# Reworked final normalisation and store stage: image 0 split between two engines around the inverse deviation, with new shift arithmetic and store hand-offs

A Trainium2 kernel in raw Bass, reviewed for correctness before it was run.

## The reference

~~~python
import numpy as np
import jax
import jax.numpy as jnp
def _softmax(x, axis=-1):
    return jax.nn.softmax(x, axis=axis)
def _gelu(x):
    return jax.nn.gelu(x, approximate=True)
def _silu(x):
    return jax.nn.silu(x)
def _sigmoid(x):
    return jax.nn.sigmoid(x)
def _layernorm(x, axis=-1, eps=1e-05):
    m = jnp.mean(x, axis=axis, keepdims=True)
    v = jnp.var(x, axis=axis, keepdims=True)
    return (x - m) / jnp.sqrt(v + eps)
def _scatter_add(tgt, idx, src, axis=0):
    return tgt.at[idx].add(src)
def _segment_sum(src, seg, n):
    return jax.ops.segment_sum(src, seg, n)
kernel_name = 'mk_conv_seq_d2_conv_nchw256_r2_9fb0ec'
def setup_inputs(seed: int=0):
    np.random.seed(seed)
    _w = jnp.asarray
    def _rec_inputs():
        import jax
        import jax.numpy as jnp
        _gk = jax.random.key(seed)
        x = 7.22e-05 + 1 * jax.random.normal(jax.random.fold_in(_gk, 1), (8, 128, 32, 32), jnp.float32)
        return x
    x = _rec_inputs()
    def _L0_conv_setup():
        import jax, jax.numpy as jnp
        import numpy as np
        C = 128
        C_BAR = C // 8
        key = jax.random.key(seed)
        ks = jax.random.split(key, 8)
        B, H, W = (8, 32, 32)
        s = lambda fan_in: 1.0 / np.sqrt(fan_in)
        x = jax.random.normal(ks[0], (B, C, H, W), dtype=jnp.float32)
        Wf = jax.random.normal(ks[1], (C_BAR, C), dtype=jnp.float32) * s(C)
        bf = jax.random.normal(ks[2], (C_BAR,), dtype=jnp.float32) * 0.01
        Wg = jax.random.normal(ks[3], (C_BAR, C), dtype=jnp.float32) * s(C)
        bg = jax.random.normal(ks[4], (C_BAR,), dtype=jnp.float32) * 0.01
        Wh = jax.random.normal(ks[5], (C, C), dtype=jnp.float32) * s(C)
        bh = jax.random.normal(ks[6], (C,), dtype=jnp.float32) * 0.01
        gamma = jnp.full((1,), 0.5, dtype=jnp.float32)
        return {'x': x, 'Wf': Wf, 'bf': bf, 'Wg': Wg, 'bg': bg, 'Wh': Wh, 'bh': bh, 'gamma': gamma}
    _L0_conv_all = _L0_conv_setup()
    _L0_conv_in = {k: v for k, v in _L0_conv_all.items() if k in ('Wf', 'bf', 'Wg', 'bg', 'Wh', 'bh', 'gamma')}
    del _L0_conv_all
    def _L1_conv_setup():
        import jax, jax.numpy as jnp
        import numpy as np
        NUM_GROUPS = 32
        NUM_FEATURES = 128
        EPS = 1e-05
        key = jax.random.key(seed)
        x = jax.random.normal(key, (32, NUM_FEATURES, 32, 32), dtype=jnp.float32)
        gamma = jnp.ones((NUM_FEATURES,), jnp.float32)
        beta = jnp.zeros((NUM_FEATURES,), jnp.float32)
        return {'x': x, 'gamma': gamma, 'beta': beta}
    _L1_conv_all = _L1_conv_setup()
    _L1_conv_in = {k: v for k, v in _L1_conv_all.items() if k in ('gamma', 'beta')}
    del _L1_conv_all
    return {'x': x, 'L0_conv_Wf': _L0_conv_in['Wf'], 'L0_conv_bf': _L0_conv_in['bf'], 'L0_conv_Wg': _L0_conv_in['Wg'], 'L0_conv_bg': _L0_conv_in['bg'], 'L0_conv_Wh': _L0_conv_in['Wh'], 'L0_conv_bh': _L0_conv_in['bh'], 'L0_conv_gamma': _L0_conv_in['gamma'], 'L1_conv_gamma': _L1_conv_in['gamma'], 'L1_conv_beta': _L1_conv_in['beta']}
def reference(x, L0_conv_Wf, L0_conv_bf, L0_conv_Wg, L0_conv_bg, L0_conv_Wh, L0_conv_bh, L0_conv_gamma, L1_conv_gamma, L1_conv_beta):
    import jax
    import jax.numpy as jnp
    def _L0_conv_ref(x, Wf, bf, Wg, bg, Wh, bh, gamma):
        import jax, jax.numpy as jnp
        import numpy as np
        C = 128
        C_BAR = C // 8
        B, Cc, H, W = x.shape
        N = H * W
        xf = x.reshape(B, Cc, N)
        x_f = jnp.einsum('oc,bcn->bon', Wf, xf) + bf[None, :, None]
        x_g = jnp.einsum('oc,bcn->bon', Wg, xf) + bg[None, :, None]
        x_h = jnp.einsum('oc,bcn->bon', Wh, xf) + bh[None, :, None]
        s = jnp.einsum('bci,bcj->bij', x_f, x_g)
        beta = jax.nn.softmax(s, axis=-1)
        o = jnp.einsum('bci,bij->bcj', x_h, beta).reshape(B, Cc, H, W)
        return x + gamma[0] * o
    def _L1_conv_ref(x, gamma, beta):
        import jax, jax.numpy as jnp
        import numpy as np
        NUM_GROUPS = 32
        NUM_FEATURES = 128
        EPS = 1e-05
        B, C, H, W = x.shape
        k = NUM_FEATURES // NUM_GROUPS
        x_flat = x.reshape(B, C, H * W)
        nrm = jnp.linalg.norm(x_flat, axis=2, keepdims=True)
        x_n = x_flat / jnp.maximum(nrm, 1e-12)
        cos = jnp.einsum('bcn,bdn->cd', x_n, x_n) / B
        _, idx = jax.lax.top_k(-jnp.abs(cos).T, k)
        s = x.sum(axis=(2, 3))
        sq = (x * x).sum(axis=(2, 3))
        gs = s + s[:, idx[:, 1:]].sum(axis=-1)
        gsq = sq + sq[:, idx[:, 1:]].sum(axis=-1)
        N = k * H * W
        mean = gs / N
        var = gsq / N - mean * mean
        inv = jax.lax.rsqrt(var + EPS)
        x_hat = (x - mean[:, :, None, None]) * inv[:, :, None, None]
        return gamma[None, :, None, None] * x_hat + beta[None, :, None, None]
    def _gn(v, G=32, eps=1e-05):
        B_, C_, H_, W_ = v.shape
        g = v.reshape(B_, G, C_ // G, H_, W_)
        m = jnp.mean(g, axis=(2, 3, 4), keepdims=True)
        s = jnp.var(g, axis=(2, 3, 4), keepdims=True)
        return ((g - m) / jnp.sqrt(s + eps)).reshape(v.shape)
    def _ln_c(v, eps=1e-06):
        m = jnp.mean(v, axis=1, keepdims=True)
        s = jnp.var(v, axis=1, keepdims=True)
        return (v - m) / jnp.sqrt(s + eps)
    def _ln_t(v, eps=1e-05):
        m = jnp.mean(v, axis=-1, keepdims=True)
        s = jnp.var(v, axis=-1, keepdims=True)
        return (v - m) / jnp.sqrt(s + eps)
    def _to_tokens(v):
        B_, C_, H_, W_ = v.shape
        return v.reshape(B_, C_, H_ * W_).transpose(0, 2, 1)
    def _from_tokens(t, like):
        B_, C_, H_, W_ = like.shape
        return t.transpose(0, 2, 1).reshape(B_, C_, H_, W_)
    x = _L0_conv_ref(x, L0_conv_Wf, L0_conv_bf, L0_conv_Wg, L0_conv_bg, L0_conv_Wh, L0_conv_bh, L0_conv_gamma)
    x = _L1_conv_ref(x, L1_conv_gamma, L1_conv_beta)
    return x
_drawn_inputs = setup_inputs
def setup_inputs(seed=0):
    import zlib
    import numpy as np
    out = dict(_drawn_inputs(seed))
    spreads = {'L1_conv_gamma': (1.0, 0.2), 'L1_conv_beta': (0.0, 0.1)}
    factors = {'L0_conv_bf': 5.102, 'L0_conv_bg': 8.0, 'L0_conv_bh': 3.777}
    for name, (base, spread) in spreads.items():
        noise = np.random.default_rng([zlib.crc32(name.encode()), seed]).standard_normal(out[name].shape)
        drawn = base * np.exp(spread * noise) if base else spread * noise
        out[name] = jnp.asarray(drawn.astype(out[name].dtype))
    for name, factor in factors.items():
        out[name] = (out[name] * factor).astype(out[name].dtype)
    return out
~~~

## The kernel before

This version passed the check below.

~~~python
from contextlib import ExitStack
import numpy as np
import concourse.bass as bass
from concourse import mybir
F32 = mybir.dt.float32
F32R = mybir.dt.float32r
BF16 = mybir.dt.bfloat16
U32 = mybir.dt.uint32
ALU = mybir.AluOpType
ACT = mybir.ActivationFunctionType
AX_X = mybir.AxisListType.X
P = 128
BANK = 512
AHEAD = 4
PROBS = 6
PARTS = 5
PARTNERS = 3
NORM_FLOOR = 1e-12
GN_EPS = 1e-5
WARM_UPS = 8
WFG, BFG, NMASK, GAMMA, GNG, GNB, WHT = 0, 128, 129, 130, 131, 132, 133
BH, IDENT, IOTA, WIDE = WHT + 128, WHT + 256, WHT + 384, WHT + 512
WHOLE_FIRST = (0, 1, 2, 3, 4, 5, 6, 7)
WHOLE_LATER = (1, 4)
WHOLE_LAST = (1, 3, 5, 6)
SCORED_FIRST = (3, 4, 5, 7, 8, 9, 11, 12)
RAMP = 8
WHOLE_SECOND = (0, 1, 4)
def build(nc, x, wide, out):
    B, C, N = x.shape
    T = N // P
    H = N // BANK
    KP = 4 * 16
    TH = T // H
    L = B - 1
    TILES = T * B
    assert C == P and H == 2 and T == 8 and B >= 3
    def is_split(n):
        if T <= n < 2 * T:
            return n % T not in WHOLE_SECOND
        return n % T not in (WHOLE_FIRST if n < T else WHOLE_LATER if n < T * L else WHOLE_LAST)
    SPLIT_TILES = [n for n in range(TILES) if is_split(n)]
    split_at = {n: i for i, n in enumerate(SPLIT_TILES)}
    def scored_by(n):
        return SCORED_FIRST[max(n, 0)] if n < RAMP else min(n + AHEAD + 1, TILES)
    def handled(n, lag):
        if n < RAMP:
            return range(scored_by(n - 1), scored_by(n))
        return range(scored_by(max(n - 1 - lag, RAMP - 1)), scored_by(max(n - lag, RAMP - 1)))
    def due(n, first, later):
        def through(k):
            return min(k + (first if k < RAMP else later) + 1, TILES)
        return range(through(n - 1), through(n))
    with ExitStack() as ctx:
        def sb(name, shape, dt=F32):
            return ctx.enter_context(nc.sbuf_tensor(name, shape, dt))
        def ps(name, shape):
            return ctx.enter_context(nc.psum_tensor(name, shape, F32))
        def sem(name):
            return ctx.enter_context(nc.semaphore(name))
        xy = sb("xy", [P, B, N])
        wd = sb("wd", [P, WIDE])
        warm = sb("warm", [P, BANK], BF16)
        low_bias = sb("low_bias", [P, 1])
        fg_neg = sb("fg_neg", [P, N], F32R)
        fg_parts = [sb(f"fg_parts{i}", [P, N], F32R) for i in range(2)]
        g_rows = [sb(f"g_rows{i}", [P, N], F32R) for i in range(2)]
        values = [sb(f"values{i}", [P, T, P]) for i in range(2)]
        probs = [sb(f"probs{i}", [P, N]) for i in range(PROBS)]
        vnorm = [sb(f"vnorm{i}", [P, P]) for i in range(T)]
        probs_high = [sb(f"probs_high{i}", [P, N], F32R) for i in range(PARTS)]
        probs_low = [sb(f"probs_low{i}", [P, N], F32R) for i in range(PARTS)]
        v_high = [sb(f"v_high{i}", [P, P], F32R) for i in range(T)]
        v_low = [sb(f"v_low{i}", [P, P], F32R) for i in range(T)]
        nmax = sb("nmax", [P, T])
        rsum = sb("rsum", [P, T])
        rinv = sb("rinv", [P, T])
        v_sums = sb("v_sums", [P, T])
        squares = sb("squares", [P, N])
        yT = sb("yT", [P, T, 2 * P], F32R)
        gram_high = sb("gram_high", [P, P])
        gram_rows = sb("gram_rows", [P, P])
        sums = sb("sums", [P, H, B])
        last_sq = sb("last_sq", [P, H])
        stats = sb("stats", [P, 2 * B])
        nsq = sb("nsq", [P, B])
        rnorm = sb("rnorm", [P, B])
        mhalf = sb("mhalf", [P, B])
        cos = sb("cos", [P, P])
        half_cos = sb("half_cos", [P, P])
        others = sb("others", [P, P])
        y_turned = sb("y_turned", [P, T, P])
        nabs = sb("nabs", [P, P])
        top = sb("top", [P, 8])
        top_at = sb("top_at", [P, 8], U32)
        partner = sb("partner", [P, PARTNERS, P], BF16)
        ident_b = sb("ident_b", [P, P], BF16)
        memberT = sb("memberT", [P, P])
        shares = sb("shares", [P, 2 * B])
        mean = sb("mean", [P, B])
        msq = sb("msq", [P, B])
        var = sb("var", [P, B])
        inv = sb("inv", [P, B])
        scl = sb("scl", [P, B])
        msc = sb("msc", [P, B])
        minv = sb("minv", [P, B])
        shf = sb("shf", [P, B])
        s_ps = [ps(f"s_ps{i}", [P, N]) for i in range(2)]
        o_ps = ps("o_ps", [P, N])
        w_ps = ps("w_ps", [P, N])
        head_in = [sem("head_in0"), sem("head_in1")]
        x_in = [None] + [sem(f"x_in{b}") for b in range(1, B)]
        table_in = sem("table_in")
        wfg_in = sem("wfg_in")
        const_in = sem("const_in")
        warm_set = sem("warm_set")
        halves_set = sem("halves_set")
        zeros_set = sem("zeros_set")
        bias_ready = sem("bias_ready")
        fg_proj = sem("fg_proj")
        neg_ready = sem("neg_ready")
        parts_ready = sem("parts_ready")
        g_head = sem("g_head")
        g_moved = [sem("g_moved0"), sem("g_moved1")]
        v_proj = sem("v_proj")
        v_ready = sem("v_ready")
        scores = sem("scores")
        max_ready = sem("max_ready")
        exp_done = sem("exp_done")
        rinv_ready = sem("rinv_ready")
        high_ready = sem("high_ready")
        low_ready = sem("low_ready")
        vh_ready = sem("vh_ready")
        vl_ready = sem("vl_ready")
        vn_first = sem("vn_first")
        vn_ready = sem("vn_ready")
        first_half = sem("first_half")
        attended = sem("attended")
        y_ready = sem("y_ready")
        sq_ready = sem("sq_ready")
        sq_last = sem("sq_last")
        sums_ready = sem("sums_ready")
        nsq_ready = sem("nsq_ready")
        rnorm_ready = sem("rnorm_ready")
        yT_made = sem("yT_made")
        yT_high = sem("yT_high")
        yT_ready = sem("yT_ready")
        gram_made = sem("gram_made")
        gram_half = sem("gram_half")
        gram_scaled = sem("gram_scaled")
        gram_turned = sem("gram_turned")
        gram_added = sem("gram_added")
        half_turned = sem("half_turned")
        others_added = sem("others_added")
        turned_in = [sem("turned_in0"), sem("turned_in1")]
        tail = sem("tail")
        ident_ready = sem("ident_ready")
        partners_ready = sem("partners_ready")
        member_T = sem("member_T")
        memberT_ready = sem("memberT_ready")
        mom_made = sem("mom_made")
        var_ready = sem("var_ready")
        inv_ready = sem("inv_ready")
        scale_ready = sem("scale_ready")
        shift_ready = sem("shift_ready")
        v_out = sem("v_out")
        a_head = sem("a_head")
        a_out = sem("a_out")
        stored = sem("stored")
        ident = wd[:, IDENT:IDENT + P]
        halves = [slice(h * BANK, (h + 1) * BANK) for h in range(H)]
        f_rows, g_part_rows = slice(0, KP), slice(KP, P)
        ACT_IMAGES = [b for b in range(B) if b % 3 == 2]
        VEC_IMAGES = [b for b in range(1, B) if b % 3 != 2]
        GROUPS = [slice(0, 1), slice(1, 3), slice(3, B)]
        def shifts_for(b):
            return next(n for n, g in enumerate(GROUPS) if b < g.stop) + 1
        block = ctx.enter_context(nc.Block())
        @block.sync
        def _(sp):
            for h in range(H):
                sp.dma_start(xy[:, 0, halves[h]], x[0][:, halves[h]]).then_inc(head_in[h], 16)
            for b in range(1, B):
                if b == 2:
                    sp.wait_ge(const_in, 16)
                sp.dma_start(xy[:, b, :], x[b]).then_inc(x_in[b], 16)
            for b in range(1, B):
                for h in range(H):
                    sp.wait_ge(parts_ready, H * b + h + 1)
                    sp.dma_start(g_rows[b % 2][f_rows, halves[h]].bitcast(F32),
                                 fg_parts[b % 2][g_part_rows, halves[h]].bitcast(F32)).then_inc(g_moved[h], 16)
            sp.wait_ge(v_out, 1)
            sp.dma_start(out[0][:, halves[0]], xy[:, 0, halves[0]]).then_inc(stored, 16)
            sp.wait_ge(a_head, 1)
            sp.dma_start(out[0][:, halves[1]], xy[:, 0, halves[1]]).then_inc(stored, 16)
            for n, b in enumerate(VEC_IMAGES):
                sp.wait_ge(v_out, n + 2)
                sp.dma_start(out[b], xy[:, b, :]).then_inc(stored, 16)
            sp.wait_ge(stored, 16 * (B + 1))
        @block.gpsimd
        def _(pool):
            nc.gpsimd.memset(mhalf[:, :], -0.5).then_inc(halves_set, 1)
            pool.wait_ge(halves_set, 1)
            for i in range(2):
                nc.gpsimd.memset(g_rows[i][g_part_rows, :].bitcast(F32), 0.0).then_inc(zeros_set, 1)
            pool.wait_ge(zeros_set, 2)
            def low_part(n):
                i = split_at[n]
                pool.wait_ge(high_ready, i + 1)
                nc.gpsimd.tensor_tensor(probs_low[i % PARTS][:, :], probs[n % PROBS][:, :],
                                        probs_high[i % PARTS][:, :].bitcast(F32),
                                        ALU.subtract).then_inc(low_ready, 1)
            def invert_norm(b):
                if b < L:
                    pool.wait_ge(sq_ready, b + 1)
                    nc.gpsimd.tensor_scalar(nsq[:, b:b + 1], stats[:, b + B:b + B + 1], NORM_FLOOR ** 2, None,
                                            ALU.max).then_inc(nsq_ready, 1)
                else:
                    pool.wait_ge(sq_ready, B)
                    pool.wait_ge(sq_last, 1)
                    nc.gpsimd.tensor_scalar(nsq[:, L:B], last_sq[:, 0:1], last_sq[:, 1:2], NORM_FLOOR ** 2,
                                            ALU.add, ALU.max).then_inc(nsq_ready, 1)
                pool.wait_ge(nsq_ready, b + 1)
                nc.gpsimd.tensor_tensor(rnorm[:, b:b + 1], nsq[:, b:b + 1], mhalf[:, 0:1],
                                        ALU.pow).then_inc(rnorm_ready, 1)
            def low_values(n):
                t = n % T
                pool.wait_ge(vn_ready, n - T + 1)
                pool.wait_ge(vh_ready, split_at[n] + 1)
                nc.gpsimd.tensor_tensor(v_low[t][:, :], vnorm[t][:, :], v_high[t][:, :].bitcast(F32),
                                        ALU.subtract).then_inc(vl_ready, 1)
            for b in range(B):
                for t in range(T):
                    slot = T * b + t
                    for n in handled(slot, 3):
                        if is_split(n):
                            low_part(n)
                    for n in due(slot, 2, 1):
                        if is_split(n):
                            low_values(n)
                    if b > 0 and t == 3:
                        invert_norm(b - 1)
            invert_norm(L)
            pool.wait_ge(table_in, 1)
            pool.wait_ge(var_ready, 1)
            for g in GROUPS:
                nc.gpsimd.tensor_tensor(inv[:, g], var[:, g], mhalf[:, g], ALU.pow).then_inc(inv_ready, 1)
        @block.scalar
        def _(act):
            act.dma_start(wd[:, 0:WHT], wide[:, 0:WHT]).then_inc(wfg_in, 16)
            act.dma_start(wd[:, WHT:WIDE], wide[:, WHT:WIDE]).then_inc(const_in, 16)
            act.wait_ge(halves_set, 1)
            nc.scalar.activation(inv[:, 0:1], mhalf[:, 0:1], ACT.Exp).then_inc(table_in, 1)
            def negate_high(b, h):
                act.wait_ge(fg_proj, H * b + h + 1)
                if b > 0:
                    act.wait_ge(parts_ready, H * (b - 1) + h + 1)
                nc.scalar.activation(fg_neg[:, halves[h]], w_ps[:, halves[h]], ACT.Identity,
                                     bias=low_bias[:, 0:1], scale=wd[:, NMASK:NMASK + 1]).then_inc(neg_ready, 1)
            def exp(n):
                act.wait_ge(max_ready, n + 1)
                if n >= PROBS:
                    act.wait_ge(attended, n - PROBS + 1)
                nc.scalar.activation(probs[n % PROBS][:, :], s_ps[n % 2][:, :], ACT.Exp,
                                     bias=nmax[:, n % T:n % T + 1],
                                     accum_out=rsum[:, n % T:n % T + 1]).then_inc(exp_done, 1)
            def high_part(n):
                i = split_at[n]
                act.wait_ge(exp_done, n + 1)
                if i >= PARTS:
                    act.wait_ge(attended, SPLIT_TILES[i - PARTS] + 1)
                nc.scalar.activation(probs_high[i % PARTS][:, :], probs[n % PROBS][:, :],
                                     ACT.Copy).then_inc(high_ready, 1)
            def high_values(n):
                b, t = divmod(n, T)
                act.wait_ge(rinv_ready, n + 1)
                act.wait_ge(v_ready, H * b + t // TH + 1)
                if b > 0:
                    act.wait_ge(attended, n - T + 1)
                nc.scalar.activation(v_high[t][:, :], values[b % 2][:, t, :], ACT.Copy,
                                     scale=rinv[:, t:t + 1]).then_inc(vh_ready, 1)
            def first_values(n):
                act.wait_ge(rinv_ready, n + 1)
                act.wait_ge(v_ready, n // TH + 1)
                nc.scalar.activation(vnorm[n][:, :], values[0][:, n, :], ACT.Copy,
                                     scale=rinv[:, n:n + 1]).then_inc(vn_first, 1)
            act.wait_ge(wfg_in, 16)
            act.wait_ge(bias_ready, 1)
            for h in range(H):
                negate_high(0, h)
            exp(0)
            negate_high(1, 0)
            exp(1)
            first_values(0)
            exp(2)
            first_values(1)
            negate_high(1, 1)
            for b in range(B):
                for t in range(T):
                    slot = T * b + t
                    for n in handled(slot, 1):
                        exp(n)
                        if slot < RAMP and is_split(n):
                            high_part(n)
                    if slot >= RAMP:
                        for n in handled(slot, 2):
                            if is_split(n):
                                high_part(n)
                    for n in due(slot, 2, 2):
                        if n < T:
                            first_values(n)
                        elif is_split(n):
                            high_values(n)
                    if t == 7 and b + 2 < B:
                        negate_high(b + 2, 0)
                    if t == 0 and 0 < b < L:
                        negate_high(b + 1, 1)
                    if t == 2 and b > 0:
                        act.wait_ge(y_ready, H * b)
                        nc.scalar.activation(squares[:, :], xy[:, b - 1, :], ACT.Square,
                                             accum_out=stats[:, b - 1 + B:b + B]).then_inc(sq_ready, 1)
                    if t == 4 and b > 0:
                        act.wait_ge(yT_made, b)
                        nc.scalar.activation(yT[:, :, 0:P], w_ps[:, :].rearrange("p (t c) -> p t c", c=P),
                                             ACT.Copy).then_inc(yT_high, 1)
            act.wait_ge(y_ready, H * L + 1)
            nc.scalar.activation(squares[:, halves[0]], xy[:, L, halves[0]], ACT.Square,
                                 accum_out=last_sq[:, 0:1]).then_inc(sq_ready, 1)
            act.wait_ge(yT_made, L + 1)
            nc.scalar.activation(y_turned[:, 0:TH, :], s_ps[0][:, halves[0]].rearrange("p (t c) -> p t c", c=P),
                                 ACT.Copy).then_inc(turned_in[0], 1)
            act.wait_ge(shift_ready, 1)
            nc.scalar.activation(xy[:, 0, halves[1]], xy[:, 0, halves[1]], ACT.Identity, bias=shf[:, 0:1],
                                 scale=scl[:, 0:1]).then_inc(a_head, 1)
            for n, b in enumerate(ACT_IMAGES):
                act.wait_ge(shift_ready, shifts_for(b))
                nc.scalar.activation(xy[:, b, :], xy[:, b, :], ACT.Identity, bias=shf[:, b:b + 1],
                                     scale=scl[:, b:b + 1]).then_inc(a_out, 1)
                act.wait_ge(a_out, n + 1)
                act.dma_start(out[b], xy[:, b, :]).then_inc(stored, 16)
        @block.vector
        def _(dve):
            def row_max(n):
                dve.wait_ge(scores, n + 1)
                nc.vector.reduce_max(nmax[:, n % T:n % T + 1], s_ps[n % 2][:, :], AX_X,
                                     negate=True).then_inc(max_ready, 1)
            def invert_sum(n):
                dve.wait_ge(exp_done, n + 1)
                nc.vector.reciprocal(rinv[:, n % T:n % T + 1], rsum[:, n % T:n % T + 1]).then_inc(rinv_ready, 1)
            def scale_values(n):
                b, t = divmod(n, T)
                dve.wait_ge(rinv_ready, n + 1)
                dve.wait_ge(v_ready, H * b + t // TH + 1)
                dve.wait_ge(attended, n - T + 1)
                nc.vector.tensor_scalar(vnorm[t][:, :], values[b % 2][:, t, :], rinv[:, t:t + 1], 0.0,
                                        ALU.mult, ALU.add, accum_out=v_sums[:, t:t + 1]).then_inc(vn_ready, 1)
            def parts(to, rows, h, done):
                nc.vector.scalar_tensor_tensor(to, w_ps[rows, halves[h]], wd[rows, BFG:BFG + 1],
                                               fg_neg[rows, halves[h]].bitcast(F32), ALU.add,
                                               ALU.add).then_inc(done, 1)
            def make_parts(b, h):
                dve.wait_ge(neg_ready, H * b + h + 1)
                parts(fg_parts[b % 2][:, halves[h]], slice(0, P), h, parts_ready)
            def add_value_bias(b, h, source):
                dve.wait_ge(v_proj, H * b + h + 1)
                bias = wd[:, BH:BH + P].rearrange("p (a c) -> p a c", a=1).to_broadcast([P, TH, P])
                nc.vector.tensor_tensor(values[b % 2][:, h * TH:(h + 1) * TH, :],
                                        source[:, halves[h]].rearrange("p (t c) -> p t c", c=P),
                                        bias, ALU.add).then_inc(v_ready, 1)
            def residual(b, h):
                nc.vector.scalar_tensor_tensor(xy[:, b, halves[h]], o_ps[:, halves[h]], wd[:, GAMMA:GAMMA + 1],
                                               xy[:, b, halves[h]], ALU.mult, ALU.add,
                                               accum_out=sums[:, h, b:b + 1]).then_inc(y_ready, 1)
            def low_part(tiles, source):
                nc.vector.tensor_tensor(yT[:, tiles, P:2 * P], source.rearrange("p (t c) -> p t c", c=P),
                                        yT[:, tiles, 0:P].bitcast(F32), ALU.subtract).then_inc(yT_ready, 1)
            def scale_gram(b, product):
                dve.wait_ge(gram_made, b + 1)
                dve.wait_ge(rnorm_ready, b + 1)
                nc.vector.tensor_scalar(gram_high[:, :], product[:, 0:P], rnorm[:, b:b + 1], 0.5,
                                        ALU.mult, ALU.mult).then_inc(gram_half, 1)
                dve.wait_ge(gram_half, b + 1)
                nc.vector.scalar_tensor_tensor(gram_rows[:, :], product[:, P:2 * P], rnorm[:, b:b + 1],
                                               gram_high[:, :], ALU.mult, ALU.add).then_inc(gram_scaled, 1)
            def add_gram(b, turned):
                dve.wait_ge(gram_turned, b + 1)
                dve.wait_ge(gram_added, b + 1)
                nc.vector.scalar_tensor_tensor(half_cos[:, :], turned, rnorm[:, b:b + 1], half_cos[:, :],
                                               ALU.mult, ALU.add).then_inc(gram_added, 1)
            nc.vector.memset(warm[:, :], 0.0).then_inc(warm_set, 1)
            nc.vector.memset(half_cos[:, :], 0.0).then_inc(gram_added, 1)
            dve.wait_ge(wfg_in, 16)
            nc.vector.tensor_tensor(low_bias[:, :], wd[:, BFG:BFG + 1], wd[:, NMASK:NMASK + 1],
                                    ALU.mult).then_inc(bias_ready, 1)
            dve.wait_ge(neg_ready, 1)
            parts(g_rows[0][f_rows, halves[0]], g_part_rows, 0, g_head)
            make_parts(0, 0)
            dve.wait_ge(neg_ready, 2)
            parts(g_rows[0][f_rows, halves[1]], g_part_rows, 1, g_head)
            dve.wait_ge(const_in, 16)
            make_parts(0, 1)
            row_max(0)
            add_value_bias(0, 0, o_ps)
            row_max(1)
            add_value_bias(0, 1, o_ps)
            invert_sum(0)
            row_max(2)
            invert_sum(1)
            nc.vector.tensor_copy(ident_b[:, :], ident).then_inc(ident_ready, 1)
            for b in range(B):
                for t in range(T):
                    slot = T * b + t
                    if t == 0 and b > 0:
                        dve.wait_ge(attended, T * b)
                        for h in range(H):
                            residual(b - 1, h)
                    if t == 1 and 0 < b < L:
                        make_parts(b + 1, 0)
                    if t in (2, 3) and 0 < b < L:
                        add_value_bias(b + 1, t - 2, w_ps)
                    if t in (3, 4) and b == 0:
                        add_value_bias(1, t - 3, w_ps)
                    if t == 5 and b > 0:
                        dve.wait_ge(yT_high, b)
                        for h in range(H):
                            low_part(slice(h * TH, (h + 1) * TH), w_ps[:, halves[h]])
                    if t == 6 and b > 0:
                        scale_gram(b - 1, w_ps)
                    if t == 7 and b > 0:
                        add_gram(b - 1, w_ps[:, BANK:BANK + P])
                    for n in handled(slot, 0):
                        row_max(n)
                    if b == 0 and t in (1, 2):
                        make_parts(1, t - 1)
                    if t == 1 and 0 < b < L:
                        make_parts(b + 1, 1)
                    for n in due(slot, 2, 3):
                        invert_sum(n)
                    for n in due(slot, 2, 2):
                        if n >= T:
                            scale_values(n)
            for h in range(H):
                if h == 0:
                    dve.wait_ge(first_half, 1)
                else:
                    dve.wait_ge(attended, TILES)
                residual(L, h)
            dve.wait_ge(y_ready, H * B)
            nc.vector.scalar_tensor_tensor(squares[:, halves[1]], xy[:, L, halves[1]], 1.0, xy[:, L, halves[1]],
                                           ALU.mult, ALU.mult, accum_out=last_sq[:, 1:2]).then_inc(sq_last, 1)
            dve.wait_ge(yT_made, L + 2)
            nc.vector.tensor_copy(y_turned[:, TH:T, :],
                                  s_ps[1][:, halves[0]].rearrange("p (t c) -> p t c", c=P)).then_inc(turned_in[1], 1)
            dve.wait_ge(gram_added, B)
            dve.wait_ge(half_turned, 1)
            nc.vector.tensor_tensor(others[:, :], w_ps[:, 0:P], half_cos[:, :], ALU.add).then_inc(others_added, 1)
            dve.wait_ge(sq_ready, B)
            dve.wait_ge(sq_last, 1)
            nc.vector.tensor_tensor(stats[:, 2 * B - 1:2 * B], last_sq[:, 0:1], last_sq[:, 1:2],
                                    ALU.add).then_inc(sums_ready, 1)
            dve.wait_ge(y_ready, H * B)
            nc.vector.tensor_tensor(stats[:, 0:B], sums[:, 0, :], sums[:, 1, :], ALU.add).then_inc(sums_ready, 1)
            dve.wait_ge(gram_made, B)
            dve.wait_ge(rnorm_ready, B)
            nc.vector.tensor_scalar(gram_rows[:, :], o_ps[:, 0:P], rnorm[:, L:B], None,
                                    ALU.mult).then_inc(gram_scaled, 1)
            steps = [0]
            def step(instruction):
                steps[0] += 1
                instruction.then_inc(tail, 1)
                dve.wait_ge(tail, steps[0])
            dve.wait_ge(gram_turned, B)
            dve.wait_ge(others_added, 1)
            step(nc.vector.scalar_tensor_tensor(cos[:, :], o_ps[:, BANK:BANK + P], rnorm[:, L:B], others[:, :],
                                                ALU.mult, ALU.add))
            step(nc.vector.scalar_tensor_tensor(nabs[:, :], cos[:, :], -1.0, cos[:, :], ALU.mult, ALU.min))
            step(nc.vector.max(top[:, :], nabs[:, :]))
            step(nc.vector.max_index(top_at[:, :], top[:, :], nabs[:, :]))
            iota = wd[:, IOTA:IOTA + P].rearrange("p (a c) -> p a c", a=1).to_broadcast([P, PARTNERS, P])
            at = top_at[:, 1:PARTNERS + 1].rearrange("p (k a) -> p k a", a=1).to_broadcast([P, PARTNERS, P])
            nc.vector.tensor_tensor(partner[:, :, :], iota, at, ALU.is_equal).then_inc(partners_ready, 1)
            dve.wait_ge(sums_ready, 2)
            nc.vector.tensor_scalar(shares[:, :], stats[:, :], 1.0 / ((PARTNERS + 1) * N), None,
                                    ALU.mult).then_inc(sums_ready, 1)
            dve.wait_ge(member_T, 1)
            nc.vector.tensor_copy(memberT[:, :], w_ps[:, 0:P]).then_inc(memberT_ready, 1)
            dve.wait_ge(mom_made, 1)
            step(nc.vector.tensor_copy(mean[:, :], o_ps[:, 0:B]))
            step(nc.vector.tensor_tensor(msq[:, :], mean[:, :], mean[:, :], ALU.mult))
            nc.vector.scalar_tensor_tensor(var[:, :], o_ps[:, B:2 * B], GN_EPS, msq[:, :], ALU.add,
                                           ALU.subtract).then_inc(var_ready, 1)
            step(nc.vector.tensor_scalar(msc[:, :], mean[:, :], wd[:, GNG:GNG + 1], -1.0, ALU.mult, ALU.mult))
            for n, g in enumerate(GROUPS):
                dve.wait_ge(inv_ready, n + 1)
                nc.vector.tensor_scalar(scl[:, g], inv[:, g], wd[:, GNG:GNG + 1], None,
                                        ALU.mult).then_inc(scale_ready, 1)
                if n == 0:
                    nc.vector.tensor_scalar(shf[:, g], msc[:, g], inv[:, g], wd[:, GNB:GNB + 1], ALU.mult,
                                            ALU.add).then_inc(shift_ready, 1)
                else:
                    step(nc.vector.tensor_tensor(minv[:, g], inv[:, g], msc[:, g], ALU.mult))
                    nc.vector.tensor_scalar(shf[:, g], minv[:, g], wd[:, GNB:GNB + 1], None,
                                            ALU.add).then_inc(shift_ready, 1)
                dve.wait_ge(scale_ready, n + 1)
                dve.wait_ge(shift_ready, n + 1)
                if n == 0:
                    nc.vector.tensor_scalar(xy[:, 0, halves[0]], xy[:, 0, halves[0]], scl[:, 0:1], shf[:, 0:1],
                                            ALU.mult, ALU.add).then_inc(v_out, 1)
                for b in VEC_IMAGES:
                    if shifts_for(b) == n + 1:
                        nc.vector.tensor_scalar(xy[:, b, :], xy[:, b, :], scl[:, b:b + 1], shf[:, b:b + 1],
                                                ALU.mult, ALU.add).then_inc(v_out, 1)
        @block.tensor
        def _(pe):
            def keep_warm(to, count=WARM_UPS):
                for _ in range(count):
                    nc.tensor.matmul(to[:, halves[0]], warm[:, 0:P], warm[:, :], start=True, stop=True)
            def project_fg(b, h):
                nc.tensor.matmul(w_ps[:, halves[h]], wd[:, WFG:WFG + P], xy[:, b, halves[h]],
                                 start=True, stop=True).then_inc(fg_proj, 1)
            def project_values(b, to, h):
                for t in range(h * TH, (h + 1) * TH):
                    last = nc.tensor.matmul(to[:, t * P:(t + 1) * P], xy[:, b, t * P:(t + 1) * P],
                                            wd[:, WHT:WHT + P], start=True, stop=True)
                last.then_inc(v_proj, 1)
            def score(n):
                b, t = divmod(n, T)
                if n >= 2:
                    pe.wait_ge(exp_done, n - 1)
                if t == 0 and b > 0:
                    pe.wait_ge(g_moved[0], 16 * b)
                    pe.wait_ge(g_moved[1], 16 * b)
                if t % TH == 0:
                    pe.wait_ge(parts_ready, H * b + t // TH + 1)
                for h in halves:
                    last = nc.tensor.matmul(s_ps[n % 2][:, h], fg_parts[b % 2][:, t * P:(t + 1) * P],
                                            g_rows[b % 2][:, h], start=True, stop=True)
                last.then_inc(scores, 1)
            def attend(n):
                b, t = divmod(n, T)
                if is_split(n):
                    i = split_at[n]
                    pe.wait_ge(vl_ready, i + 1)
                    pe.wait_ge(low_ready, i + 1)
                    high, low = probs_high[i % PARTS], probs_low[i % PARTS]
                    products = [(v_high[t], high), (v_low[t], high), (v_high[t], low)]
                else:
                    if b == 0:
                        pe.wait_ge(vn_first, n + 1)
                    else:
                        pe.wait_ge(vn_ready, n - T + 1)
                    products = [(vnorm[t], probs[n % PROBS])]
                for h in range(H):
                    if t == 0 and b > 0:
                        pe.wait_ge(y_ready, H * (b - 1) + h + 1)
                    for k, (weights, rows) in enumerate(products):
                        last = nc.tensor.matmul(o_ps[:, halves[h]], weights[:, :], rows[:, halves[h]],
                                                start=(t == 0 and k == 0),
                                                stop=(t == T - 1 and k == len(products) - 1))
                    if h == 0 and n == TILES - 1:
                        last.then_inc(first_half, 1)
                last.then_inc(attended, 1)
            def transposes(source, to, tiles, first=0):
                for t in tiles:
                    last = nc.tensor.transpose(to[:, (t - first) * P:(t - first + 1) * P],
                                               source[:, t * P:(t + 1) * P], ident)
                return last
            def gram(to, tiles):
                for t in tiles:
                    last = nc.tensor.matmul(to[:, 0:2 * P], yT[:, t, 0:P], yT[:, t, :], start=(t == 0),
                                            stop=(t == T - 1))
                return last
            def turn_gram(b, to):
                pe.wait_ge(gram_scaled, b + 1)
                nc.tensor.transpose(to, gram_rows[:, :], ident).then_inc(gram_turned, 1)
            def next_fg(b, h):
                pe.wait_ge(x_in[b], 16)
                if b == 1:
                    pe.wait_ge(parts_ready, h + 1)
                    pe.wait_ge(g_head, h + 1)
                elif b == 2:
                    pe.wait_ge(v_ready, H + h + 1)
                elif h == 0:
                    pe.wait_ge(gram_scaled, b - 2)
                else:
                    pe.wait_ge(gram_added, b - 1)
                project_fg(b, h)
            def turn_y(b):
                if b < L:
                    pe.wait_ge(v_ready, H * (b + 2))
                else:
                    pe.wait_ge(gram_added, b)
                transposes(xy[:, b - 1, :], w_ps, range(T)).then_inc(yT_made, 1)
            def next_values(b, h):
                pe.wait_ge(parts_ready, H * b + h + 1)
                project_values(b, w_ps, h)
            pe.wait_ge(warm_set, 1)
            keep_warm(o_ps)
            pe.wait_ge(wfg_in, 16)
            for h in range(H):
                pe.wait_ge(head_in[h], 16)
                project_fg(0, h)
            pe.wait_ge(const_in, 16)
            for h in range(H):
                project_values(0, o_ps, h)
            pe.wait_ge(zeros_set, 2)
            pe.wait_ge(g_head, H)
            score(0)
            score(1)
            next_fg(1, 0)
            next_fg(1, 1)
            score(2)
            pe.wait_ge(v_ready, H)
            keep_warm(o_ps, 5)
            for b in range(B):
                for t in range(T):
                    slot = T * b + t
                    for n in handled(slot, 0):
                        score(n)
                    if t == 7 and b + 2 < B:
                        next_fg(b + 2, 0)
                    if t == 0 and 0 < b < L:
                        next_fg(b + 1, 1)
                    attend(slot)
                    if t in (1, 2) and 0 < b < L:
                        next_values(b + 1, t - 1)
                    if t in (2, 3) and b == 0:
                        next_values(1, t - 2)
                    if t == 3 and b > 0:
                        turn_y(b)
                    if t == 5 and b > 0:
                        pe.wait_ge(yT_ready, H * b)
                        gram(w_ps, range(T)).then_inc(gram_made, 1)
                    if t == 6 and b > 0:
                        turn_gram(b - 1, w_ps[:, BANK:BANK + P])
            pe.wait_ge(gram_added, B)
            nc.tensor.transpose(w_ps[:, 0:P], half_cos[:, :], ident).then_inc(half_turned, 1)
            for h in range(H):
                pe.wait_ge(y_ready, H * L + 1 + h)
                transposes(xy[:, L, :], s_ps[h], range(h * TH, (h + 1) * TH), first=h * TH).then_inc(yT_made, 1)
            for t in range(T):
                if t % TH == 0:
                    pe.wait_ge(turned_in[t // TH], 1)
                last = nc.tensor.matmul(o_ps[:, 0:P], y_turned[:, t, :], y_turned[:, t, :], start=(t == 0),
                                        stop=(t == T - 1))
            last.then_inc(gram_made, 1)
            turn_gram(L, o_ps[:, BANK:BANK + P])
            pe.wait_ge(others_added, 1)
            pe.wait_ge(ident_ready, 1)
            nc.tensor.matmul(w_ps[:, 0:P], ident_b[:, :], ident_b[:, :], start=True, stop=False)
            pe.wait_ge(partners_ready, 1)
            for k in range(PARTNERS):
                last = nc.tensor.matmul(w_ps[:, 0:P], partner[:, k, :], ident_b[:, :], start=False,
                                        stop=(k == PARTNERS - 1))
            last.then_inc(member_T, 1)
            pe.wait_ge(memberT_ready, 1)
            pe.wait_ge(sums_ready, 3)
            nc.tensor.matmul(o_ps[:, 0:2 * B], memberT[:, :], shares[:, :], start=True, stop=True).then_inc(mom_made, 1)
def kernel(x, L0_conv_Wf, L0_conv_bf, L0_conv_Wg, L0_conv_bg, L0_conv_Wh, L0_conv_bh, L0_conv_gamma,
           L1_conv_gamma, L1_conv_beta):
    import concourse.bacc as bacc
    from concourse.bass_utils import run_bass_kernel_spmd
    f32 = np.float32
    a = {k: np.asarray(v) for k, v in locals().items() if k.startswith(("x", "L"))}
    B, C, Hh, Ww = a["x"].shape
    CB = a["L0_conv_Wf"].shape[0]
    wide = np.zeros((P, WIDE), f32)
    wide[:, WFG:WFG + P] = np.concatenate([a["L0_conv_Wf"].T] * 4 + [a["L0_conv_Wg"].T] * 4, axis=1)
    wide[:, WHT:WHT + P] = a["L0_conv_Wh"].T
    wide[:, BH:BH + P] = a["L0_conv_bh"][None, :]
    wide[:, IDENT:IDENT + P] = np.eye(P, dtype=f32)
    wide[:, IOTA:IOTA + P] = np.arange(P, dtype=f32)[None, :]
    wide[:, BFG] = np.concatenate([a["L0_conv_bf"]] * 4 + [a["L0_conv_bg"]] * 4)
    low = np.repeat(np.array([0, 1, 0, 1, 0, 0, 1, 1], f32), CB)
    wide[:, NMASK] = np.where(low > 0, f32(-1), f32(0))
    wide[:, GAMMA] = a["L0_conv_gamma"][0]
    wide[:, GNG] = a["L1_conv_gamma"]
    wide[:, GNB] = a["L1_conv_beta"]
    arrays = {"x_dram": np.ascontiguousarray(a["x"].reshape(B, C, Hh * Ww)), "wide_dram": wide}
    nc = bacc.Bacc("TRN2", target_bir_lowering=False, num_devices=1)
    args = [nc.dram_tensor(k, v.shape, F32, kind="ExternalInput").ap() for k, v in arrays.items()]
    args.append(nc.dram_tensor("out_dram", (B, C, Hh * Ww), F32, kind="ExternalOutput").ap())
    build(nc, *args)
    r = run_bass_kernel_spmd(nc, [arrays], core_ids=[0])
    return r.results[0]["out_dram"].reshape(B, C, Hh, Ww)
~~~

## The change

The change shortens the tail after the group moments are known. Image 0 is centred and multiplied by the norm weight while GpSimd still computes the inverse deviation, with VectorE taking the first 256 columns and ScalarE the other 768, so only one scale-and-add remains once `inv` arrives. The other images keep the scale-and-shift form, with the shift taken from `inv * weight * mean`. Stores leave in smaller pieces, image 1 in halves and image 0 in three parts, and ScalarE issues its own parts.

~~~diff
--- before.py
+++ after.py
@@ -101,9 +101,10 @@
         msq = sb("msq", [P, B])
         var = sb("var", [P, B])
         inv = sb("inv", [P, B])
         scl = sb("scl", [P, B])
-        msc = sb("msc", [P, B])
+        msc = sb("msc", [P, 1])
+        neg_weight = sb("neg_weight", [P, 1])
         minv = sb("minv", [P, B])
         shf = sb("shf", [P, B])
         s_ps = [ps(f"s_ps{i}", [P, N]) for i in range(2)]
         o_ps = ps("o_ps", [P, N])
@@ -158,8 +159,14 @@
         partners_ready = sem("partners_ready")
         member_T = sem("member_T")
         memberT_ready = sem("memberT_ready")
         mom_made = sem("mom_made")
+        neg_weight_ready = sem("neg_weight_ready")
+        mean_ready = sem("mean_ready")
+        centred = sem("centred")
+        a_mean = sem("a_mean")
+        a_centred = sem("a_centred")
+        minv_ready = sem("minv_ready")
         var_ready = sem("var_ready")
         inv_ready = sem("inv_ready")
         scale_ready = sem("scale_ready")
         shift_ready = sem("shift_ready")
@@ -168,14 +175,15 @@
         a_out = sem("a_out")
         stored = sem("stored")
         ident = wd[:, IDENT:IDENT + P]
         halves = [slice(h * BANK, (h + 1) * BANK) for h in range(H)]
+        quarter, rest = slice(0, BANK // 2), slice(BANK // 2, N)
         f_rows, g_part_rows = slice(0, KP), slice(KP, P)
         ACT_IMAGES = [b for b in range(B) if b % 3 == 2]
         VEC_IMAGES = [b for b in range(1, B) if b % 3 != 2]
         GROUPS = [slice(0, 1), slice(1, 3), slice(3, B)]
         def shifts_for(b):
-            return next(n for n, g in enumerate(GROUPS) if b < g.stop) + 1
+            return next(n for n, g in enumerate(GROUPS) if b < g.stop)
         block = ctx.enter_context(nc.Block())
         @block.sync
         def _(sp):
             for h in range(H):
@@ -189,15 +197,16 @@
                     sp.wait_ge(parts_ready, H * b + h + 1)
                     sp.dma_start(g_rows[b % 2][f_rows, halves[h]].bitcast(F32),
                                  fg_parts[b % 2][g_part_rows, halves[h]].bitcast(F32)).then_inc(g_moved[h], 16)
             sp.wait_ge(v_out, 1)
-            sp.dma_start(out[0][:, halves[0]], xy[:, 0, halves[0]]).then_inc(stored, 16)
-            sp.wait_ge(a_head, 1)
-            sp.dma_start(out[0][:, halves[1]], xy[:, 0, halves[1]]).then_inc(stored, 16)
-            for n, b in enumerate(VEC_IMAGES):
-                sp.wait_ge(v_out, n + 2)
+            sp.dma_start(out[0][:, quarter], xy[:, 0, quarter]).then_inc(stored, 16)
+            for h in range(H):
+                sp.wait_ge(v_out, h + 2)
+                sp.dma_start(out[1][:, halves[h]], xy[:, 1, halves[h]]).then_inc(stored, 16)
+            for n, b in enumerate(VEC_IMAGES[1:]):
+                sp.wait_ge(v_out, n + 4)
                 sp.dma_start(out[b], xy[:, b, :]).then_inc(stored, 16)
-            sp.wait_ge(stored, 16 * (B + 1))
+            sp.wait_ge(stored, 16 * (B + 3))
         @block.gpsimd
         def _(pool):
             nc.gpsimd.memset(mhalf[:, :], -0.5).then_inc(halves_set, 1)
             pool.wait_ge(halves_set, 1)
@@ -328,12 +337,23 @@
                                  accum_out=last_sq[:, 0:1]).then_inc(sq_ready, 1)
             act.wait_ge(yT_made, L + 1)
             nc.scalar.activation(y_turned[:, 0:TH, :], s_ps[0][:, halves[0]].rearrange("p (t c) -> p t c", c=P),
                                  ACT.Copy).then_inc(turned_in[0], 1)
-            act.wait_ge(shift_ready, 1)
-            nc.scalar.activation(xy[:, 0, halves[1]], xy[:, 0, halves[1]], ACT.Identity, bias=shf[:, 0:1],
-                                 scale=scl[:, 0:1]).then_inc(a_head, 1)
+            act.wait_ge(mean_ready, 1)
+            act.wait_ge(neg_weight_ready, 1)
+            nc.scalar.activation(msc[:, 0:1], mean[:, 0:1], ACT.Copy, scale=neg_weight[:, 0:1]).then_inc(a_mean, 1)
+            act.wait_ge(a_mean, 1)
+            nc.scalar.activation(xy[:, 0, rest], xy[:, 0, rest], ACT.Identity, bias=msc[:, 0:1],
+                                 scale=wd[:, GNG:GNG + 1]).then_inc(a_centred, 1)
+            act.wait_ge(a_centred, 1)
+            act.wait_ge(inv_ready, 1)
+            for n, part in enumerate((slice(BANK // 2, BANK), halves[1])):
+                nc.scalar.activation(xy[:, 0, part], xy[:, 0, part], ACT.Identity, bias=wd[:, GNB:GNB + 1],
+                                     scale=inv[:, 0:1]).then_inc(a_head, 1)
+                act.wait_ge(a_head, n + 1)
+                act.dma_start(out[0][:, part], xy[:, 0, part]).then_inc(stored, 16)
             for n, b in enumerate(ACT_IMAGES):
+                act.wait_ge(scale_ready, shifts_for(b))
                 act.wait_ge(shift_ready, shifts_for(b))
                 nc.scalar.activation(xy[:, b, :], xy[:, b, :], ACT.Identity, bias=shf[:, b:b + 1],
                                      scale=scl[:, b:b + 1]).then_inc(a_out, 1)
                 act.wait_ge(a_out, n + 1)
@@ -481,36 +501,40 @@
             nc.vector.tensor_tensor(partner[:, :, :], iota, at, ALU.is_equal).then_inc(partners_ready, 1)
             dve.wait_ge(sums_ready, 2)
             nc.vector.tensor_scalar(shares[:, :], stats[:, :], 1.0 / ((PARTNERS + 1) * N), None,
                                     ALU.mult).then_inc(sums_ready, 1)
+            nc.vector.tensor_scalar(neg_weight[:, :], wd[:, GNG:GNG + 1], -1.0, None,
+                                    ALU.mult).then_inc(neg_weight_ready, 1)
             dve.wait_ge(member_T, 1)
             nc.vector.tensor_copy(memberT[:, :], w_ps[:, 0:P]).then_inc(memberT_ready, 1)
             dve.wait_ge(mom_made, 1)
-            step(nc.vector.tensor_copy(mean[:, :], o_ps[:, 0:B]))
+            nc.vector.tensor_copy(mean[:, :], o_ps[:, 0:B]).then_inc(mean_ready, 1)
+            dve.wait_ge(mean_ready, 1)
             step(nc.vector.tensor_tensor(msq[:, :], mean[:, :], mean[:, :], ALU.mult))
             nc.vector.scalar_tensor_tensor(var[:, :], o_ps[:, B:2 * B], GN_EPS, msq[:, :], ALU.add,
                                            ALU.subtract).then_inc(var_ready, 1)
-            step(nc.vector.tensor_scalar(msc[:, :], mean[:, :], wd[:, GNG:GNG + 1], -1.0, ALU.mult, ALU.mult))
-            for n, g in enumerate(GROUPS):
-                dve.wait_ge(inv_ready, n + 1)
+            nc.vector.tensor_scalar(xy[:, 0, quarter], xy[:, 0, quarter], mean[:, 0:1], wd[:, GNG:GNG + 1],
+                                    ALU.subtract, ALU.mult).then_inc(centred, 1)
+            dve.wait_ge(centred, 1)
+            dve.wait_ge(inv_ready, 1)
+            nc.vector.tensor_scalar(xy[:, 0, quarter], xy[:, 0, quarter], inv[:, 0:1], wd[:, GNB:GNB + 1],
+                                    ALU.mult, ALU.add).then_inc(v_out, 1)
+            for n, g in enumerate(GROUPS[1:]):
+                dve.wait_ge(inv_ready, n + 2)
+                nc.vector.scalar_tensor_tensor(minv[:, g], inv[:, g], wd[:, GNG:GNG + 1], mean[:, g], ALU.mult,
+                                               ALU.mult).then_inc(minv_ready, 1)
                 nc.vector.tensor_scalar(scl[:, g], inv[:, g], wd[:, GNG:GNG + 1], None,
                                         ALU.mult).then_inc(scale_ready, 1)
-                if n == 0:
-                    nc.vector.tensor_scalar(shf[:, g], msc[:, g], inv[:, g], wd[:, GNB:GNB + 1], ALU.mult,
-                                            ALU.add).then_inc(shift_ready, 1)
-                else:
-                    step(nc.vector.tensor_tensor(minv[:, g], inv[:, g], msc[:, g], ALU.mult))
-                    nc.vector.tensor_scalar(shf[:, g], minv[:, g], wd[:, GNB:GNB + 1], None,
-                                            ALU.add).then_inc(shift_ready, 1)
+                dve.wait_ge(minv_ready, n + 1)
+                nc.vector.tensor_scalar(shf[:, g], minv[:, g], -1.0, wd[:, GNB:GNB + 1], ALU.mult,
+                                        ALU.add).then_inc(shift_ready, 1)
                 dve.wait_ge(scale_ready, n + 1)
                 dve.wait_ge(shift_ready, n + 1)
-                if n == 0:
-                    nc.vector.tensor_scalar(xy[:, 0, halves[0]], xy[:, 0, halves[0]], scl[:, 0:1], shf[:, 0:1],
-                                            ALU.mult, ALU.add).then_inc(v_out, 1)
                 for b in VEC_IMAGES:
                     if shifts_for(b) == n + 1:
-                        nc.vector.tensor_scalar(xy[:, b, :], xy[:, b, :], scl[:, b:b + 1], shf[:, b:b + 1],
-                                                ALU.mult, ALU.add).then_inc(v_out, 1)
+                        for part in (halves if b == 1 else [slice(0, N)]):
+                            nc.vector.tensor_scalar(xy[:, b, part], xy[:, b, part], scl[:, b:b + 1],
+                                                    shf[:, b:b + 1], ALU.mult, ALU.add).then_inc(v_out, 1)
         @block.tensor
         def _(pe):
             def keep_warm(to, count=WARM_UPS):
                 for _ in range(count):
~~~

## The check

The check is the build for the chip, then a run in the instruction-level simulator with its race detector on. The run must end, and the outputs must be finite and agree with the reference within bounds. The ways it can end:

A. it passes
B. a data race: two accesses to the same memory (SBUF, PSUM or DRAM) that nothing orders, a PSUM bank conflict among them
C. a semaphore race: a wait that different increments can meet, or an increment or clear that is not ordered with a wait and can change what the wait sees
D. deadlock or hang: instructions wait on each other for ever, whether the build finds the cycle, the simulator stops, or the run times out
E. NaN or inf turns up in an output or on the way
F. wrong values: finite, but they differ from the reference by more than the check allows
G. a read of memory that was never written or still holds another tile's data, or an access out of bounds
H. the build refuses the kernel: no space, an operand or instruction that the hardware rules do not allow, or a check of the builder such as low-precision accumulation
I. the chip stops the program with an error

## The review, before the run

With B = 8, N = 1024 and H = 2, `ACT_IMAGES` is [2, 5], `VEC_IMAGES` is [1, 3, 4, 6, 7] and the groups are 0:1, 1:3 and 3:8.

**Image 0, two writers.** VectorE writes `quarter` (0:256) and ScalarE writes `rest` (256:1024), which are disjoint bytes. Each engine makes two in-place passes. VectorE puts `dve.wait_ge(centred, 1)` between its passes and ScalarE puts `act.wait_ge(a_centred, 1)` between its own. Those waits are needed: the Trainium skill's VectorE page says a same-engine read after write is not safe without one.

**ScalarE starts earlier than before.** It used to wait on `shift_ready` and now waits on `mean_ready`. Earlier users of `xy[:, 0, rest]` are SP's input loads, the PE projections and transposes, the VectorE residual and ScalarE's Square. The mean copy follows `dve.wait_ge(mom_made, 1)`, the last PE matmul. VectorE has by then also waited on `y_ready` 16 and `sq_ready` 8. Every older access is ordered.

**Small operands.**
- `neg_weight`: written by VectorE; ScalarE waits on `neg_weight_ready`.
- `mean`: written once; ScalarE and VectorE both wait on `mean_ready`.
- `msc`: now [P, 1], written and read only by ScalarE with `a_mean` between; no reader of the old width remains.
- `inv[:, 0:1]`: both engines wait on `inv_ready` 1. GpSimd then writes columns 1:3 and 3:8, which are disjoint. The early ScalarE table write is ordered by `pool.wait_ge(table_in, 1)`.
- `msq` and `var`: `step` separates them; GpSimd waits on `var_ready`.
- `wd` weight and bias columns 131 and 132 lie in the `wfg_in` transfer, which both engines awaited.

**Group indices.** `shifts_for` lost its `+ 1`, so images 1 and 2 give 1 and images 3 to 7 give 2. The loop over `GROUPS[1:]` increments `scale_ready`, `shift_ready` and `minv_ready` once per trip. Image 2 therefore waits for 1 and image 5 for 2. `dve.wait_ge(inv_ready, n + 2)` asks for 2 and 3, and GpSimd makes 3 increments. ScalarE now waits on `scale_ready` explicitly as well as `shift_ready`.

**`v_out` counts.** The quarter makes 1, image 1's halves make 2 and 3, and images 3, 4, 6, 7 make 4 to 7. SP waits for 1, then `h + 2` = 2 and 3, then `n + 4` = 4 to 7. The order matches.

**`stored` counts.** SP starts 1 + 2 + 4 = 7 transfers. ScalarE starts 2 for image 0 and 2 for its own images. That is 11, and the wait is `16 * (B + 3)` = 16 * 11. Two queues share this semaphore, but it is waited on only at the full total, so no partial count can be mistaken.

**Store coverage.** Image 0 is 0:256, 256:512 and 512:1024, image 1 is two halves, and the rest are whole. Nothing is missed or written twice. `act.wait_ge(a_head, n + 1)` precedes each ScalarE store of image 0, and the next activation writes other columns.

**Deadlock.** VectorE produces mean and var, GpSimd produces inv, then both engines finish and stores follow. VectorE and GpSimd wait on nothing from ScalarE's new section. The `step` counter numbers itself, so removing steps is harmless.

**Numerics.** VectorE gives (x − mean)·w·inv + beta. ScalarE gives (x·w − mean·w)·inv + beta. The others give scale inv·w and shift −(inv·w·mean) + beta. All agree with the reference up to fp32 rounding.

**Operand rules.** All operands start at partition 0. A pointer bias with a pointer scale already occurs in `negate_high`, and Copy with a pointer scale in `high_values`. SBUF changes only slightly, and six new semaphores leave the count below the 256 on the core, of which some are reserved.

**Least trusted place.** `nc.vector.tensor_scalar(shf[:, g], minv[:, g], -1.0, wd[:, GNB:GNB + 1], ...)` has an immediate first and a pointer second. The old kernel used only the opposite mix. The skill's page on DVE scalar operands describes an fp32 immediate beside another scalar of any dtype and places no restriction on order, so this should build.

Chances: A 94%, B 2%, C 1%, D 0.5%, E 0.3%, F 0.8%, G 0.3%, H 1%, I 0.1%.

Forecast: A

## The result

The version passed the check. It also gave the right result on a Trainium2 chip.

## Which parts matter

Each of these was run through the same check:

- the change without its part at lines 193 to 336 (from `sp.dma_start(out[0][:, halves[0]], xy[:, 0, halves[0]]).then_inc(store`) of the kernel before: read memory that it had not written, or went out of bounds ("RuntimeError: Attempt to read data for sbuf tensor shf (id: 90) accessed memory that's uninitialized")
- the change without its part at lines 488 to 512 (from `step(nc.vector.tensor_copy(mean[:, :], o_ps[:, 0:B]))`) of the kernel before: was refused by the build ("AssertionError: tensor_scalar free size mismatch: AP[0] has 1 elements per partition, AP[1] has 8 elements per partition /   line 705, in kernel: build(nc, *args) /   line 361, in build: @block.vector")

## Why

The change moves image 0 away from `scl` and `shf`. Producers, consumers and the width of `msc` had to move together, and the two left-out runs show this.

**Column 0 of `shf`.** VectorE now writes `shf` only in `for n, g in enumerate(GROUPS[1:]):`, that is, columns 1 to 7. With lines 193 to 336 left as before, the simulator reported a read of `shf` that was "uninitialized". The old ScalarE code reads `bias=shf[:, 0:1]` after `act.wait_ge(shift_ready, 1)`, and that wait is now met by the group 1:3. The message names the tensor but not the instruction, so tying it to that read comes from the code. In the full version ScalarE reads `shf` and `scl` only for images 2 and 5, and VectorE only for images 1, 3, 4, 6 and 7. All these columns are written.

**Width of `msc`.** It is now `[P, 1]`. With lines 488 to 512 left as before, VectorE still computes `msc[:, :]` from the eight columns of `mean`, and the build refused it: "AP[0] has 1 elements per partition, AP[1] has 8 elements per partition". The full version writes `msc[:, 0:1]` on ScalarE alone.

**In-place passes over image 0.** VectorE owns columns 0:256 and ScalarE 256:1024. `dve.wait_ge(centred, 1)` and `act.wait_ge(a_centred, 1)` stand between the two passes of each engine. `act.wait_ge(a_mean, 1)` orders the write of `msc` before its use as a bias. Without any of these waits a read would follow a write on the same engine with nothing to order them (not run).

**Earlier start on ScalarE.** Its wait moved from `shift_ready` to `mean_ready`. VectorE copies `mean` only after `dve.wait_ge(mom_made, 1)`, which follows the last matmul. By then VectorE has also waited for `y_ready` 16 and `sq_ready` 8. Older accesses to image 0 are therefore ordered.

**Group numbers.** `shifts_for` gives 1 for images 1 and 2, and 2 for images 3 to 7. `shift_ready` and `scale_ready` each receive two increments. Had the old `+ 1` stayed, image 5 would wait for a third increment that never comes, and VectorE would never process images 3, 4, 6 and 7 (not run).

**Store counts.** `v_out` rises once for the quarter, twice for image 1 and four times for the rest. SP waits for 1, then 2 and 3, then 4 to 7. SP starts seven stores and ScalarE four, so `16 * (B + 3)` is 176, or eleven times 16. The old total of 144 would have let SP finish with stores perhaps still in flight (not run).

**Arithmetic.** The VectorE part gives (x − mean)·w·inv + beta. The ScalarE part adds −mean·w to x·w before multiplying by `inv`. The other images use `shf` = −inv·w·mean + beta. The three forms agree algebraically, and the run kept them within the bounds.

The left-out runs removed large blocks. They do not show that each single wait is necessary, nor do they measure the time saved.

## On a chip

A simulator pass leaves real engine and DMA timing open; here the version also gave the right result on a Trainium2 chip, though how often it was run is not shown. One place to read for timing is `stored`, which two issuing queues share: the Trainium skill's page "DMA: Bandwidth & Descriptors" says a partial count does not tell which transfers landed, and the code waits only for the full 176.

## The review in hindsight

The forecast of A was right. The deciding steps were the counts worked out with numbers: the new `shifts_for` values against two increments of `shift_ready`, the seven `v_out` increments against SP's waits, and eleven stores against `16 * (B + 3)`. The place it trusted least, the immediate-then-pointer `tensor_scalar` for `shf`, built and gave right values.

There is one real gap. The review checked that no reader of the old width of `msc` remains; the second left-out run shows why the width matters, though what the build refused there was a full-width write. It did not make the matching check for column 0 of `shf` and `scl`, which VectorE no longer writes. The first left-out run failed on `shf` for lack of a write. Listing the remaining readers, images 2 and 5 on ScalarE and images 1, 3, 4, 6 and 7 on VectorE, would have closed it from the code.

## What to carry to other kernels

When a change stops writing part of a buffer, list every remaining reader of that part on every engine: a semaphore wait can still be met by another group's increment while the bytes were never written, as the `shf` run, read together with the code, indicates. When a buffer is narrowed, check every access to it, whole or sliced, against the new width, as the build's refusal over `msc` showed. When group numbers or store pieces change, recount increments against every wait on each engine.
